# Attention phase: probability-times-value accumulation rescheduled to one key block per unit, issued in two column parts, with its evacuation moved earlier

A Trainium2 kernel in raw Bass, reviewed for correctness before it was run.

## The reference

~~~python
import numpy as np
import jax
import jax.numpy as jnp
def _softmax(x, axis=-1):
    return jax.nn.softmax(x, axis=axis)
def _gelu(x):
    return jax.nn.gelu(x, approximate=True)
def _silu(x):
    return jax.nn.silu(x)
def _sigmoid(x):
    return jax.nn.sigmoid(x)
def _layernorm(x, axis=-1, eps=1e-05):
    m = jnp.mean(x, axis=axis, keepdims=True)
    v = jnp.var(x, axis=axis, keepdims=True)
    return (x - m) / jnp.sqrt(v + eps)
def _scatter_add(tgt, idx, src, axis=0):
    return tgt.at[idx].add(src)
def _segment_sum(src, seg, n):
    return jax.ops.segment_sum(src, seg, n)
kernel_name = 'mk_seq_preln_d1_jaxref_r8_403096'
def setup_inputs(seed: int=0):
    np.random.seed(seed)
    _w = jnp.asarray
    def _L0_attn_setup():
        import jax, jax.numpy as jnp
        import numpy as np
        import math
        B, S, E, H = (2, 256, 128, 8)
        Dh = E // H
        def _pos_encoding(s, e):
            pos = jnp.arange(s, dtype=jnp.float32)[:, None]
            div = jnp.exp(jnp.arange(0, e, 2, dtype=jnp.float32) * (-math.log(10000.0) / e))
            pe = jnp.zeros((s, e), jnp.float32)
            pe = pe.at[:, 0::2].set(jnp.sin(pos * div))
            pe = pe.at[:, 1::2].set(jnp.cos(pos * div))
            return pe
        def _rel_shift(ps):
            b, h, s1, s2 = ps.shape
            padded = jnp.pad(ps, ((0, 0), (0, 0), (0, 0), (1, 0)))
            return padded.reshape(b, h, s2 + 1, s1)[:, :, 1:, :].reshape(b, h, s1, s2)
        def _forward(inputs, ln_gamma, ln_beta, Wq, bq, Wk, bk, Wv, bv, Wp, u_bias, v_bias, Wo, bo):
            b, s, e = inputs.shape
            mu = inputs.mean(-1, keepdims=True)
            var = inputs.var(-1, keepdims=True)
            xn = (inputs - mu) / jnp.sqrt(var + 1e-05) * ln_gamma + ln_beta
            xh = xn.reshape(b, s, H, Dh)
            q = xh @ Wq + bq
            k = xh @ Wk + bk
            v = xh @ Wv + bv
            pe = _pos_encoding(s, e).reshape(s, H, Dh)
            p = pe @ Wp
            content = jnp.einsum('bqhd,bkhd->bhqk', q + u_bias, k)
            pos_score = jnp.einsum('bqhd,khd->bhqk', q + v_bias, p)
            pos_score = _rel_shift(pos_score)
            score = (content + pos_score) / jnp.sqrt(jnp.float32(e))
            attn = jax.nn.softmax(score, axis=-1)
            ctx = jnp.einsum('bhqk,bkhd->bqhd', attn, v).reshape(b, s, e)
            return ctx @ Wo + bo
        key = jax.random.key(seed)
        ks = jax.random.split(key, 9)
        g = lambda k, shp: jax.random.normal(k, shp, jnp.float32) * 0.02
        return {'inputs': jax.random.normal(ks[0], (B, S, E), jnp.float32), 'ln_gamma': jnp.ones((E,), jnp.float32), 'ln_beta': jnp.zeros((E,), jnp.float32), 'Wq': g(ks[1], (Dh, Dh)), 'bq': jnp.zeros((Dh,), jnp.float32), 'Wk': g(ks[2], (Dh, Dh)), 'bk': jnp.zeros((Dh,), jnp.float32), 'Wv': g(ks[3], (Dh, Dh)), 'bv': jnp.zeros((Dh,), jnp.float32), 'Wp': g(ks[4], (Dh, Dh)), 'u_bias': g(ks[5], (H, Dh)), 'v_bias': g(ks[6], (H, Dh)), 'Wo': g(ks[7], (E, E)), 'bo': jnp.zeros((E,), jnp.float32)}
    _L0_attn_in = _L0_attn_setup()
    def _L0_ffn_setup():
        import jax, jax.numpy as jnp
        import numpy as np
        SQRT_2_PI = 0.7978845608028654
        GELU_COEF = 0.044715
        LN_EPS = 1e-06
        TOP_K = 2
        def gelu_kernel(x):
            inner = SQRT_2_PI * (x + GELU_COEF * x ** 3)
            return 0.5 * x * (1.0 + jnp.tanh(inner))
        key = jax.random.key(seed)
        ks = jax.random.split(key, 8)
        B, S, D, F, E = (2, 256, 128, 512, 8)
        s = lambda d: 1.0 / np.sqrt(d)
        return {'x': jax.random.normal(ks[0], (B, S, D), jnp.float32), 'Wr1': jax.random.normal(ks[1], (D, D // 2), jnp.float32) * s(D), 'br1': jnp.zeros((D // 2,), jnp.float32), 'ln_scale': jnp.ones((D // 2,), jnp.float32), 'ln_bias': jnp.zeros((D // 2,), jnp.float32), 'Wr2': jax.random.normal(ks[2], (D // 2, E), jnp.float32) * s(D // 2), 'br2': jnp.zeros((E,), jnp.float32), 'W1': jax.random.normal(ks[3], (E, D, 2 * F), jnp.float32) * s(D), 'b1': jnp.zeros((E, 2 * F), jnp.float32), 'W2': jax.random.normal(ks[4], (E, F, D), jnp.float32) * s(F), 'b2': jnp.zeros((E, D), jnp.float32)}
    _L0_ffn_in = _L0_ffn_setup()
    _d = {'L0_attn_inputs': _L0_attn_in['inputs'], 'L0_attn_ln_gamma': _L0_attn_in['ln_gamma'], 'L0_attn_ln_beta': _L0_attn_in['ln_beta'], 'L0_attn_Wq': _L0_attn_in['Wq'], 'L0_attn_bq': _L0_attn_in['bq'], 'L0_attn_Wk': _L0_attn_in['Wk'], 'L0_attn_bk': _L0_attn_in['bk'], 'L0_attn_Wv': _L0_attn_in['Wv'], 'L0_attn_bv': _L0_attn_in['bv'], 'L0_attn_Wp': _L0_attn_in['Wp'], 'L0_attn_u_bias': _L0_attn_in['u_bias'], 'L0_attn_v_bias': _L0_attn_in['v_bias'], 'L0_attn_Wo': _L0_attn_in['Wo'], 'L0_attn_bo': _L0_attn_in['bo'], 'L0_ffn_Wr1': _L0_ffn_in['Wr1'], 'L0_ffn_br1': _L0_ffn_in['br1'], 'L0_ffn_ln_scale': _L0_ffn_in['ln_scale'], 'L0_ffn_ln_bias': _L0_ffn_in['ln_bias'], 'L0_ffn_Wr2': _L0_ffn_in['Wr2'], 'L0_ffn_br2': _L0_ffn_in['br2'], 'L0_ffn_W1': _L0_ffn_in['W1'], 'L0_ffn_b1': _L0_ffn_in['b1'], 'L0_ffn_W2': _L0_ffn_in['W2'], 'L0_ffn_b2': _L0_ffn_in['b2']}
    _x0 = _d['L0_attn_inputs']
    _d['L0_attn_inputs'] = jax.random.normal(jax.random.fold_in(jax.random.key(seed), 1), (8, 1024, 128), dtype=_x0.dtype)
    del _x0
    return _d
def reference(L0_attn_inputs, L0_attn_ln_gamma, L0_attn_ln_beta, L0_attn_Wq, L0_attn_bq, L0_attn_Wk, L0_attn_bk, L0_attn_Wv, L0_attn_bv, L0_attn_Wp, L0_attn_u_bias, L0_attn_v_bias, L0_attn_Wo, L0_attn_bo, L0_ffn_Wr1, L0_ffn_br1, L0_ffn_ln_scale, L0_ffn_ln_bias, L0_ffn_Wr2, L0_ffn_br2, L0_ffn_W1, L0_ffn_b1, L0_ffn_W2, L0_ffn_b2):
    def _L0_attn_ref(inputs, ln_gamma, ln_beta, Wq, bq, Wk, bk, Wv, bv, Wp, u_bias, v_bias, Wo, bo):
        import jax, jax.numpy as jnp
        import numpy as np
        import math
        B, S, E, H = (2, 256, 128, 8)
        Dh = E // H
        def _pos_encoding(s, e):
            pos = jnp.arange(s, dtype=jnp.float32)[:, None]
            div = jnp.exp(jnp.arange(0, e, 2, dtype=jnp.float32) * (-math.log(10000.0) / e))
            pe = jnp.zeros((s, e), jnp.float32)
            pe = pe.at[:, 0::2].set(jnp.sin(pos * div))
            pe = pe.at[:, 1::2].set(jnp.cos(pos * div))
            return pe
        def _rel_shift(ps):
            b, h, s1, s2 = ps.shape
            padded = jnp.pad(ps, ((0, 0), (0, 0), (0, 0), (1, 0)))
            return padded.reshape(b, h, s2 + 1, s1)[:, :, 1:, :].reshape(b, h, s1, s2)
        def _forward(inputs, ln_gamma, ln_beta, Wq, bq, Wk, bk, Wv, bv, Wp, u_bias, v_bias, Wo, bo):
            b, s, e = inputs.shape
            mu = inputs.mean(-1, keepdims=True)
            var = inputs.var(-1, keepdims=True)
            xn = (inputs - mu) / jnp.sqrt(var + 1e-05) * ln_gamma + ln_beta
            xh = xn.reshape(b, s, H, Dh)
            q = xh @ Wq + bq
            k = xh @ Wk + bk
            v = xh @ Wv + bv
            pe = _pos_encoding(s, e).reshape(s, H, Dh)
            p = pe @ Wp
            content = jnp.einsum('bqhd,bkhd->bhqk', q + u_bias, k)
            pos_score = jnp.einsum('bqhd,khd->bhqk', q + v_bias, p)
            pos_score = _rel_shift(pos_score)
            score = (content + pos_score) / jnp.sqrt(jnp.float32(e))
            attn = jax.nn.softmax(score, axis=-1)
            ctx = jnp.einsum('bhqk,bkhd->bqhd', attn, v).reshape(b, s, e)
            return ctx @ Wo + bo
        return _forward(inputs, ln_gamma, ln_beta, Wq, bq, Wk, bk, Wv, bv, Wp, u_bias, v_bias, Wo, bo)
    def _L0_ffn_ref(x, Wr1, br1, ln_scale, ln_bias, Wr2, br2, W1, b1, W2, b2):
        import jax, jax.numpy as jnp
        import numpy as np
        SQRT_2_PI = 0.7978845608028654
        GELU_COEF = 0.044715
        LN_EPS = 1e-06
        TOP_K = 2
        def gelu_kernel(x):
            inner = SQRT_2_PI * (x + GELU_COEF * x ** 3)
            return 0.5 * x * (1.0 + jnp.tanh(inner))
        E = W1.shape[0]
        h = jnp.einsum('bsd,dk->bsk', x, Wr1) + br1
        mu = jnp.mean(h, axis=-1, keepdims=True)
        var = jnp.mean((h - mu) ** 2, axis=-1, keepdims=True)
        h = (h - mu) * jax.lax.rsqrt(var + LN_EPS) * ln_scale + ln_bias
        h = gelu_kernel(h)
        router_logits = jnp.einsum('bsk,ke->bse', h, Wr2) + br2
        routing_probs = jax.nn.softmax(router_logits, axis=-1)
        top_k_probs, top_k_indices = jax.lax.top_k(routing_probs, TOP_K)
        top_k_probs = top_k_probs / jnp.sum(top_k_probs, axis=-1, keepdims=True)
        expert_mask = jnp.sum(jax.nn.one_hot(top_k_indices, E, dtype=x.dtype) * top_k_probs[..., None], axis=-2)
        output = jnp.zeros_like(x)
        for e in range(E):
            x12 = jnp.einsum('bsd,df->bsf', x, W1[e]) + b1[e]
            x1, x2 = jnp.split(x12, 2, axis=-1)
            g = x1 * gelu_kernel(x2)
            y = jnp.einsum('bsf,fd->bsd', g, W2[e]) + b2[e]
            output = output + y * expert_mask[:, :, e][:, :, None]
        return output
    x = L0_attn_inputs
    x = x + _L0_attn_ref(_layernorm(x, axis=-1), L0_attn_ln_gamma, L0_attn_ln_beta, L0_attn_Wq, L0_attn_bq, L0_attn_Wk, L0_attn_bk, L0_attn_Wv, L0_attn_bv, L0_attn_Wp, L0_attn_u_bias, L0_attn_v_bias, L0_attn_Wo, L0_attn_bo)
    x = x + _L0_ffn_ref(_layernorm(x, axis=-1), L0_ffn_Wr1, L0_ffn_br1, L0_ffn_ln_scale, L0_ffn_ln_bias, L0_ffn_Wr2, L0_ffn_br2, L0_ffn_W1, L0_ffn_b1, L0_ffn_W2, L0_ffn_b2)
    return x
_drawn_inputs = setup_inputs
def setup_inputs(seed=0):
    import zlib
    import numpy as np
    out = dict(_drawn_inputs(seed))
    spreads = {'L0_attn_ln_gamma': (1.0, 0.6),
     'L0_attn_ln_beta': (0.0, 0.585),
     'L0_attn_bq': (0.0, 0.8),
     'L0_attn_bk': (0.0, 2.0),
     'L0_attn_bv': (0.0, 0.1),
     'L0_attn_bo': (0.0, 0.1),
     'L0_ffn_br1': (0.0, 0.1),
     'L0_ffn_ln_scale': (1.0, 0.2),
     'L0_ffn_ln_bias': (0.0, 0.1),
     'L0_ffn_br2': (0.0, 0.1),
     'L0_ffn_b1': (0.0, 0.1),
     'L0_ffn_b2': (0.0, 0.1)}
    factors = {'L0_attn_Wq': 8.0,
     'L0_attn_Wk': 8.0,
     'L0_attn_Wv': 5.541,
     'L0_attn_Wp': 46.883,
     'L0_attn_u_bias': 26.954,
     'L0_attn_v_bias': 173.546}
    for name, (base, spread) in spreads.items():
        noise = np.random.default_rng([zlib.crc32(name.encode()), seed]).standard_normal(out[name].shape)
        drawn = base * np.exp(spread * noise) if base else spread * noise
        out[name] = jnp.asarray(drawn.astype(out[name].dtype))
    for name, factor in factors.items():
        out[name] = (out[name] * factor).astype(out[name].dtype)
    return out
~~~

## The kernel before

This version passed the check below.

Parts that the change does not touch are left out, as marked.

~~~python
from contextlib import ExitStack
import concourse.bass as bass
from concourse import mybir
F32, F32R, BF16 = mybir.dt.float32, mybir.dt.float32r, mybir.dt.bfloat16
I32, U32 = mybir.dt.int32, mybir.dt.uint32
ALU = mybir.AluOpType
ACT = mybir.ActivationFunctionType
AX = mybir.AxisListType
B, S, E, H = 8, 1024, 128, 8
D = E // H
P = 128
NB = S // P
SCALE = float(E) ** -0.5
LN_EPS = 1e-5
FAR = -1.0e30
HALF = 512
HPB = S // HALF
S1U = NB * HPB + HPB
S2U = NB + 1
S1_BUFS = 3
RING = 4
LATE = 2
SLOTS = 4
AHEAD = 2
FEAT = 2 * D
KROWS = 3 * FEAT
MROW = KROWS
STK = 6 * 16
STRIPS = 4
VW = 32
RH = 64
NX = 8
TOPK = 2
F = 512
ROUTER_EPS = 1e-6
TOKENS = B * S
HALVES = 2
ROWS = HALVES * P
REGION = TOKENS + ROWS
ROW = E + 4
TILES = TOPK * TOKENS // ROWS + NX
TABLE = TILES + 4
TURNS = 4
FIRST = 1
CHUNKS = F // P
GELU_IN, GELU_CUBE = 0.7978845608028654, 0.044715
ADD_N = HALVES * 16
# ... lines 48 to 51 left out
def attention_phase(nc, dram, keep):
    ctx = ExitStack()
    with ctx:
        def sb(name, shape, dt=F32):
            return ctx.enter_context(nc.sbuf_tensor(name, shape, dt))
        def pb(name, shape):
            return ctx.enter_context(nc.psum_tensor(name, shape, F32))
        def sem(name):
            return ctx.enter_context(nc.semaphore(name))
# ... lines 61 to 79 left out
        xn = sb("xn", [P, NB, E])
        parts = {n: (sb(n + "_h", [P, S], F32R), sb(n + "_l", [P, S], F32R)) for n in ("c", "k", "gl", "gu")}
        QL, QU, K = keep["stacks"]
        parts["pe"] = (QL[:, SLOTS - 1, :], QU[:, SLOTS - 1, :])
        prob = [keep["b2"]] + [sb(f"prob{i}", [P, S]) for i in range(1, RING)]
        upper_diag = [sb(f"upper_diag{i}", [P, S]) for i in range(2)]
        ctxp = sb("ctxp", [P, S // STRIPS])
        ctx_all = sb("ctx_all", [P, NB, H, D + 1])
        vext = sb("vext", [P, NB, H, D + 1])
        held = sb("held", [P, NB, H, D])
        vsh = sb("vsh", [P, NB, H, D])
# ... lines 91 to 115 left out
        passed, changed, padi = sb("passed", [1, TABLE]), sb("changed", [1, TABLE - 2]), sb("padi", [1, NX], I32)
        padrow = prob[1][:, 0:HALVES * ROW].rearrange("p (a r) -> p a r", r=ROW)
        past, used = (prob[i][:, 0:TABLE * (NX - 1)].rearrange("p (t e) -> p t e", e=NX - 1) for i in (2, 3))
        pA = [pb(f"pA{i}", [P, HALF]) for i in range(S1_BUFS)]
        pB, pC = pb("pB", [P, S]), pb("pC", [P, S // STRIPS])
        pM, pE = pb("pM", [P, HALF]), pb("pE", [P, HALF])
        d_w, d_cst, d_x, d_res, d_x2 = sem("weights_in"), sem("constants_in"), sem("x_in"), sem("residual_in"), sem("x2_out")
# ... lines 123 to 125 left out
        mrow_in = [sem(f"mrow_in{i}") for i in range(2)]
        s2_ready, p_exp, p_mask, pv_done = sem("s2_ready"), sem("p_exp"), sem("p_mask"), sem("pv_done")
        diag_masked, lower_masked = sem("upper_diagonals_masked"), sem("lower_diagonal_masked")
        ctx_evac, psup_done = sem("ctx_evac"), sem("psup_done")
        m_ready, m_done, w_ready, w_done = sem("m_ready"), sem("m_done"), sem("w_ready"), sem("w_done")
        e_ready, e_done, hi_done = sem("e_ready"), sem("e_done"), sem("hi_done")
        ln, low_done, pos, norm, rs_done, res_done = (sem(n) for n in ("ln", "low_done", "positions", "norm", "rs_done", "residual_biased"))
        placed, moved = sem("head_values_placed"), sem("values_shifted")
        upper, swapped = sem("upper_form_ready"), sem("r_swapped")
        stk, stored = [sem(f"stk{i}") for i in range(SLOTS)], sem("operands_stored")
# ... lines 136 to 138 left out
        r_pos, scattered, copied_out, going_out = sem("router_places"), sem("rows_scattered"), sem("rows_copied_out"), sem("rows_going_out")
        t_dve, set_pad, t_pad = sem("t_dve"), sem("set_pad"), sem("t_pad")
        pe_stored, first_stored = sem("positions_stored"), [sem(f"first_operands_stored{i}") for i in range(2)]
        block = ctx.enter_context(nc.Block())
        LN_N, LOW_N, POS_N, NORM_N, HI_N, RS_N = 3 * NB, 8, 8, 6, 8, 4
        E_AT = [1, 2, 4, 6, 7, 8, 9, 10]
        E_N, PIECES = E_AT[-1], len(E_AT)
        M_AT = {"row 1": ((0, 3),), "context 7": ((0, 5),), "turn 0": ((1, 0),), "turn 1": ((1, 2),), "out 0": ((1, 5),), "out 1": ((1, 7),),
                "row 3": ((2, 3),), "context 1": ((2, 5),), "row 4": ((3, 1),), "rows 0": ((3, 3),), "rows 1": ((3, 5),), "context 2": ((3, 7),),
                "row 5": ((4, 1),), "hidden": ((4, 3), (4, 5)), "context 3": ((4, 7),), "fold": ((5, 3),), "context 4": ((5, 5),), "logits": ((6, 2),),
                "context 5": ((6, 5),), "ranks": ((7, 0),), "row 8": ((7, 3),), "context 6": ((7, 5),)}
        W_AT = {"row 2": ((1, 3),), "context 0": ((1, 5),), "values 0": ((4, 5), (4, 7)), "row 6": ((5, 0),), "values 1": ((5, 5), (5, 7)),
                "row 7": ((6, 0),), "super": ((6, 3), (6, 5))}
        PLACES_AT = ((7, 1), (7, 4), (7, 6))
        ACT_OUT = {"row 1": (0, 4), "turn 0": (1, 1), "turn 1": (1, 4), "row 2": (1, 4), "context 0": (1, 6), "row 3": (2, 4), "context 1": (2, 6),
                   "rows 0": (3, 4), "rows 1": (3, 6), "context 2": (3, 8), "values 0": (4, 8), "context 3": (4, 8), "row 6": (5, 1), "fold": (5, 4),
                   "context 4": (5, 6), "values 1": (5, 8), "row 7": (6, 1), "context 5": (6, 6), "context 6": (7, 6)}
        DVE_OUT = {"context 7": (0, 6), "out 0": (1, 6), "out 1": (2, 0), "row 4": (3, 2), "row 5": (4, 2), "hidden": (4, 6), "logits": (6, 4),
                   "super": (6, 6), "ranks": PLACES_AT[0], "row 8": (7, 4)}
        PROJECT_AT = {4: ((0, 0), (0, 2)), 5: ((0, 5), (0, 7)), 6: ((2, 0), (2, 2)), 7: ((2, 5), (2, 7)),
                      0: ((6, 7),), 1: ((7, 0),), 2: ((7, 2), (7, 3)), 3: ((7, 5), (7, 7))}
        PROJECT_OUT = {4: (0, 4), 5: (0, 8), 6: (2, 4), 7: (2, 8), 0: (6, 8), 1: (7, 1), 2: (7, 4), 3: (7, 8)}
        EARLY = 4
        ROW_0_AT = (1, 5)
        UPPER_AT, UPPER_OUT = (((3, 2), (3, 3)), ((3, 7), (4, 0))), ((3, 4), (4, 1))
        SPLITS = (("c", 0), ("c", 1), ("k", 0), ("k", 1), ("gu", 0), ("gl", 0), ("gl", 1), ("gu", 1))
        HIGH_AT = {(0, 1): 0, (1, 6): 1, (2, 6): 2, (3, 1): 3, (3, 6): 5, (3, 8): 6}
        LOW_AT = {(1, 2): 0, (2, 3): 1, (2, 7): 2, (3, 2): 3, (3, 6): 4, (4, 1): 5, (4, 3): 6, (4, 4): 7}
        POSITIONS_AT = ((1, 1), (1, 4), (1, 8), (2, 1), (2, 4), (2, 6), (5, 4), (5, 6))
        NORMALIZE_AT = (1, 4, 6, 6, 6, 8)
        CONTEXT_OUT_AT, LN_STATS_AT = 4, {1: (0, 1, 2), 4: (3, 4), 6: (5,), 8: (6, 7, 8)}
        LN_AT = ((4, 6), (4, 6), (4, 6), (5, 1), (5, 1), (5, 6), (6, 1), (6, 1))
        RSTD_AT = ((3, 2), (3, 4), (3, 5), (3, 7))
        RESIDUAL_AT, LAST_HEADS_AT, FIRST_HEADS_AT = ((7, 1), (7, 4)), (0, 6), (6, 4)
        STATS_AT, AGGREGATE_AT, APPLY_AT, ROOT_AT = ((2, 1), (2, 4)), (2, 6), ((3, 0), (3, 1), (3, 3), (3, 4)), (2, 7)
        HIDDEN_AT, HIDDEN_ROOT_AT, NORM_HIDDEN_AT = ((4, 6), (4, 7)), (4, 8), ((5, 1), (5, 2))
        CUBE_AT, TANH_AT, GELU_AT, TOP_AT, EXP_AT = (5, 6), (5, 8), (6, 1), ((6, 4), (6, 6), (6, 7), (6, 8)), (7, 1)
        SCATTER_AT = ((0, 1), (0, 4), (0, 6), (0, 8), (1, 6), (3, 1), (3, 6), (3, 8), (4, 4), (4, 6), (5, 1), (5, 8), (6, 1), (6, 4), (6, 6), (6, 8))
        SCAT_N = 16 * len(SCATTER_AT)
        RLN_N, RLN_STATS = 3 * NB + 1, 2 * NB
        RHID_N, RTOP_N, RTOP_DLT, RPOS_N = 3 * NB, 2 * NB + 5, 2 * NB + 1, 8
        D_R, SET_R = 16 * 3, 16
        M_PRO, M_N, W_N = 5, len(M_AT), len(W_AT)
        M_IDX, W_IDX = ({name: n for n, name in enumerate(at)} for at in (M_AT, W_AT))
        LAST = {name: n for n, name in enumerate(("context 7", "turn 0", "turn 1", "rows 0", "rows 1", "hidden", "fold", "logits", "ranks"))}
        def m_at(b, name):
            return b * M_N + M_PRO + (LAST if isinstance(b, int) else M_IDX)[name]
        def w_at(b, name):
            return b * W_N + W_IDX[name]
        PLACES = {"c": ((0, 0), (1, 0)), "k": ((2, 0),), "gl": ((0, 1),), "gu": ((1, 1),)}
        ST_N = 16 * 4 * sum(len(p) for p in PLACES.values())
        STORE_AT = {2: ("c",), 3: ("k",), 4: ("gl", "gu")}
        READY = {"c": 2, "k": 4, "gl": 7, "gu": 8}
        PAIRS_AT = {1: (-1, 6), 4: (0, 0), 6: (0, 2), 8: (0, 4)}
        FOUR, SIDE = H // 2, P // 2
        def stored_to(nb, op, low, row, side):
            return dram["operands"][bass.ds(nb % 2, 1), op, FOUR * side:FOUR * side + FOUR, 2 * low + row, :, :].rearrange("o h d s -> (o d) h s")
        def stored_from(name, low, side):
            return parts[name][low][SIDE * side:SIDE * side + SIDE, :].bitcast(F32)
        DVE_SET, DVE_BIAS, POOL_SET = 12, 10, 15
        D_W, D_CST = 16 * 8, 16 * 5
        EVEN, MOVED_N = P - 16, 48
        ORDER = (0, 1, 2, 3, 4, 5, 6, 7, 16, 8, 9, 10, 17, 11, 12, 13, 14, 15)
        def piece(n):
            qb, k0 = n // HPB, (n % HPB) * HALF
            return qb, k0, min(max(P * (qb + 1) - k0, 0), HALF)
        @block.sync
        def _(sp):
            sp.dma_start(xt[:, :, :], dram["x"][0].rearrange("(t p) e -> p t e", p=P)).then_inc(d_x, 16)
            for t, n in ((w_q, "wq"), (w_k, "wk"), (w_v, "wv"), (w_p, "wp"), (w_o, "wo")):
                sp.dma_start(t[:, :], dram[n]).then_inc(d_w, 16)
            sp.dma_start(cols[:, :], dram["cols"]).then_inc(d_w, 16)
            sp.dma_start(vu[:, :], dram["vu"]).then_inc(d_w, 16)
            sp.dma_start(bo_rows[:, :], dram["bo"].partition_broadcast(P)).then_inc(d_w, 16)
            for i, t in enumerate(rot):
                sp.dma_start(t[:, :], dram["rot"][i]).then_inc(d_cst, 16)
            sp.dma_start(to_upper[:, :], dram["to_upper"]).then_inc(d_cst, 16)
            sp.dma_start(g_lo[:, 0:S], dram["pe"]).then_inc(d_cst, 16)
            sp.dma_start(hsum[:, :], dram["hsum"]).then_inc(d_cst, 16)
            sp.dma_start(wr1[:, :], dram["wr1"]).then_inc(d_r, 16)
            sp.dma_start(r_cols[:, :], dram["r_cols"]).then_inc(d_r, 16)
            sp.dma_start(r_rows[:, :], dram["r_rows"].partition_broadcast(P)).then_inc(d_r, 16)
            def swap(nb):
                sp.wait_ge(e_done, nb * E_N + E_AT[5])
# ... lines 223 to 226 left out
            def stack(nb, h):
                s = h % SLOTS
                for op, dst in enumerate((QL, QU, K)):
                    split = FEAT if dst is K else 2 * FEAT
                    for lo, hi in ((0, split), (split, KROWS)):
                        sp.dma_start(dst[lo:hi, s, :].bitcast(F32),
                                     dram["operands"][bass.ds(nb % 2, 1), op, h % H, 0:(hi - lo) // D, :, :].rearrange("o g d s -> (o g) d s")).then_inc(stk[s], 16)
            def maximum_row(h):
                s = h % SLOTS
# ... lines 236 to 279 left out
            with batches(nc, sp) as b:
                for h in range(H):
# ... lines 282 to 301 left out
                    if h == 3:
                        sp.wait_ge(m_ready, m_at(b, "turn 1") + 1)
                        sp.wait_ge(placed, b * 2 + 2)
                        for lo, hi in ((0, EVEN), (EVEN, P - 1)):
                            sp.dma_start(vsh[lo:hi, :, :, :], held[lo + 1:hi + 1, :, :, :]).then_inc(moved, 16)
                        sp.dma_start(vsh[P - 1:P, 0:NB - 1, :, :], held[0:1, 1:NB, :, :]).then_inc(moved, 16)
                    for name in STORE_AT.get(h, ()):
# ... lines 309 to 354 left out
        def _(po):
# ... lines 356 to 358 left out
            po.memset(cmask[:, :, :], 0.0).then_inc(set_pool, 1)
            po.memset(vext[:, :, :, :], 0.0).then_inc(set_pool, 1)
            for i in range(1, RING):
                po.memset(prob[i][:, :], 1.0).then_inc(set_pool, 1)
            po.memset(mhalf[:, :], -0.5).then_inc(set_pool, 1)
            po.wait_ge(set_pool, 9)
# ... lines 365 to 372 left out
            po.affine_select(out=lmask[:, 8 * P:8 * P + 1], in_=lmask[:, 8 * P:8 * P + 1], compare_op=ALU.not_equal, fill=FAR, base=1 - P,
                             pattern=[[0, 1]], channel_multiplier=1).then_inc(set_pool, 1)
            po.memset(vext[:, :, :, D:D + 1], 1.0).then_inc(set_pool, 1)
            def rstd(nb, i):
                at = nb * RS_N
# ... lines 378 to 467 left out
            with batches(nc, po) as b:
                for h in range(H):
                    for u in range(S2U):
# ... lines 471 to 478 left out
                        else:
                            kb = u - 1
                            if kb > 0:
                                po.memset(prob[kb % RING][0:1, P * kb - 1:P * kb], 0.0)
                            p = prob[kb % RING][:, P * kb:P * kb + P]
                            po.affine_select(out=p, in_=p, compare_op=ALU.is_ge, fill=0.0, base=0,
                                             pattern=[[1, P]], channel_multiplier=-1).then_inc(lower_masked, 1)
                            po.wait_ge(lower_masked, b * (H * NB) + h * NB + kb + 1)
                            if kb == 0:
                                po.wait_ge(diag_masked, b * H + h + 1)
                            po.tensor_tensor(p, p, upper_diag[h % 2][:, P * kb:P * kb + P], ALU.add).then_inc(p_mask, 1)
                        if (h, u) in RESIDUAL_AT:
                            residual(b + 1, RESIDUAL_AT.index((h, u)))
# ... lines 492 to 509 left out
        def _(pe):
            pe.wait_ge(set_pool, POOL_SET)
            pe.sem_inc(s2_ready, 1)
            pe.sem_inc(pv_done, LATE)
            def project(nb, j, part=0, parts=1):
                first = nb == 0 if isinstance(nb, int) else False
                dst = (pE, *pA)[j % 4] if first else pE
                if j == 0:
                    pe.wait_ge(ln, (nb + 1) * LN_N)
                if part == 0 and not first:
                    pe.wait_ge(e_done, nb * E_N + (E_AT[j - 1] if j else 0))
                elif part == 0 and j >= 2:
                    pe.wait_ge(e_done, E_AT[max(j - 4, j % 2 + (2 if j >= 4 else 0))])
                if j < 2:
                    for t in range(4):
                        mm = pe.transpose(dst[:, P * t:P * t + P], xn[:, 4 * j + t, :], ident[:, :])
                else:
                    w, src = ((w_q, xnT), (w_p, qv), (w_k, xnT))[j // 2 - 1]
                    lo, hi = HALF * part // parts, HALF * (part + 1) // parts
                    at = HALF * (j % 2)
                    mm = pe.matmul(dst[:, lo:hi], w[:, :], src[:, at + lo:at + hi], start=True, stop=True)
                if part == parts - 1:
                    mm.then_inc(e_ready, 1)
            def upper_form(half, dst, part=0, parts=1):
                lo, hi = HALF * part // parts, HALF * (part + 1) // parts
                c = HALF * half + 1
                return pe.matmul(dst[:, lo:hi], to_upper[:, :], g_lo[:, c + lo:c + hi], start=True, stop=True)
            def super_scores(part=0, parts=1):
                for blk in range(NB * part // parts, NB * (part + 1) // parts):
                    mm = pe.matmul((pM if parts == 1 else pE)[:, H * blk:H * blk + H], t2[:, P * blk:P * blk + P], hsum[:, :], start=True, stop=True)
                return mm
            def values(half, dst, part=0, parts=1):
                for t in range(4 * part // parts, 4 * (part + 1) // parts):
                    c = P * (4 * half + t)
                    mm = pe.matmul(dst[:, P * t:P * t + P], xnT[:, c:c + P], w_v[:, :], start=True, stop=True)
# ... lines 545 to 548 left out
            def context_turned(b, h, dst):
                pe.wait_ge(ctx_evac, b * H + h + 2)
                for i in range(S // STRIPS // P):
                    mm = pe.transpose(dst[:, P * i:P * i + P], ctxp[:, P * i:P * i + P], ident[:, :])
                return mm
            def first_pass(b, h, n):
                s = h % SLOTS
                if n == 0:
                    pe.wait_ge(stk[s], b * (2 * STK) + (h // SLOTS + 1) * STK)
                if not (isinstance(b, int) and h == 0 and n < S1_BUFS):
                    pe.wait_ge(s1_read, b * (H * S1U) + h * S1U + n - S1_BUFS + 1)
                dst = pA[n % S1_BUFS]
                n = ORDER[n]
                if n < NB * HPB:
                    qb, k0, low = piece(n)
                    q = slice(P * qb, P * qb + P)
                    if low > 0:
                        mm = pe.matmul(dst[:, 0:low], QL[0:KROWS, s, q], K[0:KROWS, s, k0:k0 + low], start=True, stop=True)
                    if low < HALF:
                        mm = pe.matmul(dst[:, low:HALF], QU[0:KROWS, s, q], K[0:KROWS, s, k0 + low:k0 + HALF], start=True, stop=True)
                else:
                    for i in range(4):
                        q = slice(P * (4 * (n % 2) + i), P * (4 * (n % 2) + i) + P)
                        mm = pe.matmul(dst[:, P * i:P * i + P], QU[0:KROWS, s, q], K[0:KROWS, s, q], start=True, stop=True)
                mm.then_inc(s1_ready, 1)
            def second_pass(b, h, u, half):
                s = h % SLOTS
                if u == 0 and half == 0:
                    pe.wait_ge(mrow_in[h % 2], b * (H * 16) + (h // 2 + 1) * 32)
                pe.wait_ge(p_exp, HPB * (b * (H * S2U) + h * S2U + u) + half + 1)
                r, q0 = MROW + 1, HALF * half
                if u > 0:
                    kb = u - 1
                    k = slice(P * kb, P * kb + P)
                    up = min(max(P * kb - q0, 0), HALF)
                    if up > 0:
                        mm = pe.matmul(pB[:, q0:q0 + up], K[0:r, s, k], QU[0:r, s, q0:q0 + up], start=True, stop=True)
                    if up < HALF:
                        mm = pe.matmul(pB[:, q0 + up:q0 + HALF], K[0:r, s, k], QL[0:r, s, q0 + up:q0 + HALF], start=True, stop=True)
                else:
                    for k0 in range(q0, q0 + HALF, P):
                        k = slice(k0, k0 + P)
                        mm = pe.matmul(pB[:, k], K[0:r, s, k], QU[0:r, s, k], start=True, stop=True)
                mm.then_inc(s2_ready, 1)
            def context(b, h, kb):
                quarter = S // STRIPS
                pe.wait_ge(p_mask, b * (H * NB) + h * NB + kb + 1 + LATE)
                if kb == 0:
                    pe.wait_ge(ctx_evac, b * H + h + 1)
                if kb == 0 and h in (0, H // 2):
                    pe.wait_ge(placed, b * 2 + (1 if h == 0 else 2))
                for strip in range(STRIPS):
                    mm = pe.matmul(pC[VW * strip:VW * strip + D + 1, :], vext[:, kb, h % H, :], prob[kb % RING][:, quarter * strip:quarter * strip + quarter],
                                   start=(kb == 0), stop=(kb == NB - 1), skip_group_check=True)
                mm.then_inc(pv_done, 1)
            for j in range(2):
                project(0, j)
            pe.wait_ge(d_w, D_W)
            pe.wait_ge(set_dve, DVE_BIAS)
            for j in range(2, PIECES):
                project(0, j)
            pe.matmul(pM[:, 0:E], bv_wide[:, :], w_o[:, :], start=True, stop=True).then_inc(m_ready, 1)
            pe.wait_ge(d_cst, D_CST)
            pe.wait_ge(e_done, E_N)
            pe.wait_ge(pos, 6)
            for half in range(2):
                upper_form(half, (pE, pA[0])[half]).then_inc(upper, 1)
            pe.wait_ge(m_done, 1)
            pe.wait_ge(pos, POS_N)
            super_scores().then_inc(m_ready, 1)
            for i in range(2):
                pe.wait_ge(m_done, 2 + i)
                values(i, pM).then_inc(m_ready, 1)
            pe.wait_ge(low_done, LOW_N)
            for h in range(AHEAD):
                for n in range(S1U):
                    first_pass(0, h, n)
                    if h == 0 and n % 4 == 3 and n // 4 < EARLY:
                        project(1, n // 4)
                    if (h, n) == ROW_0_AT:
                        pe.wait_ge(m_done, 4)
                        row_of_maxima(0, 0, pM).then_inc(m_ready, 1)
            pe.wait_ge(set_r, 1)
            def turn_context(half, dst):
                for t in range(4):
# ... lines 634 to 660 left out
            def router_ranks(b, dst):
# ... lines 662 to 666 left out
                return mm
            def small_piece(b, name, part, parts):
                kind, which = name.split()[0], int(name.split()[-1]) if " " in name else 0
                dst = pE if name in W_AT else pM
                if part == 0 and name in M_AT:
                    pe.wait_ge(m_done, m_at(b, name))
                elif part == 0 and name == "row 2":
                    pe.wait_ge(e_done, (b + 1) * E_N + E_AT[5])
                elif part == 0 and name == "values 0":
                    pe.wait_ge(low_done, (b + 1) * LOW_N + LOW_N)
                elif part == 0:
                    pe.wait_ge(w_done, w_at(b, name))
                if kind == "row":
                    mm = row_of_maxima(b, which, dst)
                elif kind == "context":
                    mm = context_turned(b, (which + 1) % H - 1, dst)
                elif kind == "turn":
                    if which == 0:
                        pe.wait_ge(norm, b * NORM_N + NORM_N)
                    mm = turn_context(which, dst)
                elif kind == "out":
                    mm = project_out(which, dst)
                elif kind == "rows":
                    mm = router_rows(b, which, dst)
                elif name == "hidden":
                    mm = router_hidden(range(NB * part // parts, NB * (part + 1) // parts), dst)
                elif name == "fold":
                    mm = router_fold(b, dst)
                elif name == "logits":
                    mm = router_logits(b, dst)
                elif name == "ranks":
                    mm = router_ranks(b, dst)
                elif name == "super":
                    if part == 0:
                        pe.wait_ge(pos, b * POS_N + 2 * POS_N)
                    mm = super_scores(part, parts)
                else:
                    mm = values(which, dst, part, parts)
                if part == parts - 1:
                    mm.then_inc(w_ready if name in W_AT else m_ready, 1)
            for j in range(0, P, VW):
                pe.matmul(pC[j:j + VW, :], ident[:, 0:VW], prob[1][:, 0:S // STRIPS], start=True, stop=False, skip_group_check=True)
            with batches(nc, pe, 0) as b:
                for h in range(H):
                    for u in range(S2U):
                        second_pass(b, h, u, 0)
                        first_pass(b, h + AHEAD, 2 * u)
                        second_pass(b, h, u, 1)
                        first_pass(b, h + AHEAD, 2 * u + 1)
                        if u in PAIRS_AT:
                            back, kb = PAIRS_AT[u]
                            context(b, h + back, kb)
                            context(b, h + back, kb + 1)
                        for name, places in (*M_AT.items(), *W_AT.items()):
                            if (h, u) in places:
                                small_piece(b, name, places.index((h, u)), len(places))
                        for j, places in PROJECT_AT.items():
                            if (h, u) in places:
                                if (j, places.index((h, u))) == (6, 0):
                                    pe.wait_ge(w_done, w_at(b, "context 0") + 1)
                                if j == 0:
                                    pe.wait_ge(w_done, w_at(b, "super") + 1)
                                project(b + (2 if j < EARLY else 1), j, places.index((h, u)), len(places))
                        for half, places in enumerate(UPPER_AT):
                            if (h, u) == places[0]:
                                if half == 0:
                                    pe.wait_ge(e_done, (b + 1) * E_N + E_N)
                                    pe.wait_ge(pos, (b + 1) * POS_N + 6)
                                else:
                                    pe.wait_ge(low_done, (b + 1) * LOW_N + SPLITS.index(("gu", 0)) + 1)
                                upper_form(half, pE, 0, 2)
                            if (h, u) == places[1]:
                                upper_form(half, pE, 1, 2).then_inc(upper, 1)
            for kb in range(NB - LATE, NB):
                context(B, -1, kb)
            pe.wait_ge(m_done, m_at(B, "context 7"))
            context_turned(B, -1, pM).then_inc(m_ready, 1)
            pe.wait_ge(norm, (B + 1) * NORM_N)
            pe.wait_ge(m_done, m_at(B, "turn 0"))
            turn_context(0, pM).then_inc(m_ready, 1)
            pe.wait_ge(e_done, (B + 1) * E_N + E_AT[EARLY - 1])
            turn_context(1, pE).then_inc(m_ready, 1)
            pe.wait_ge(s1_read, (B * H + AHEAD) * S1U)
# ... lines 750 to 761 left out
        def _(act):
# ... lines 763 to 767 left out
            def evacuate(nb, j):
                act.wait_ge(e_ready, nb * PIECES + j + 1)
                half = slice(HALF * (j % 2), HALF * (j % 2) + HALF)
                src = (pE, *pA)[j % 4] if isinstance(nb, int) and nb == 0 else pE
                if j < 2:
                    act.activation(xnT[:, half], src[:, :], ACT.Identity, bias=cols[:, 1:2], scale=cols[:, 0:1]).then_inc(e_done, 1)
# ... lines 774 to 780 left out
            def high(nb, n):
# ... lines 782 to 787 left out
                cut = slice(HALF * half, HALF * half + HALF)
                act.activation(parts[name][0][:, cut], src[:, cut], ACT.Copy).then_inc(hi_done, 1)
            def upper_high(nb, half, src):
                act.wait_ge(upper, nb * 2 + half + 1)
                act.activation(parts["gu"][0][:, HALF * half:HALF * half + HALF], src[:, :], ACT.Copy).then_inc(hi_done, 1)
            def copied(name, src, done):
                half = int(name[-1])
# ... lines 795 to 804 left out
            def context_placed(h, src, done):
                act.activation(ctx_all[:, :, h, :].rearrange("p (c i) d -> p i c d", c=STRIPS),
                               src[:, 0:S // STRIPS].rearrange("p (i c w) -> p i c w", c=STRIPS, w=VW)[:, :, :, 0:D + 1], ACT.Copy).then_inc(done, 1)
            def normalized(nb, t):
                if t == 0:
                    act.wait_ge(rs_done, nb * RS_N + RS_N)
                act.activation(xn[:, t, :], xt[:, t, :], ACT.Identity, bias=rs[:, 3, t:t + 1], scale=rs[:, 2, t:t + 1]).then_inc(ln, 1)
            def values_placed(heads):
                act.activation(vext[:, :, heads, 0:D], held[:, :, heads, :], ACT.Copy).then_inc(placed, 1)
            def fold(b, src):
                act.wait_ge(m_ready, m_at(b, "fold") + 1)
# ... lines 816 to 824 left out
            def context_out(b, h):
                act.wait_ge(pv_done, b * (H * NB) + (h + 1) * NB + 2 * LATE)
                act.activation(ctxp[:, :], pC[:, :], ACT.Copy).then_inc(ctx_evac, 1)
            for j in range(PIECES):
                evacuate(0, j)
# ... lines 830 to 843 left out
            with batches(nc, act) as b:
                for h in range(H):
                    for u in range(S2U):
                        n = h * S2U + u
                        if u == CONTEXT_OUT_AT:
                            context_out(b, h - 1)
                        act.wait_ge(s2_ready, HPB * (b * (H * S2U) + n) + 2)
                        if u > 0:
                            act.wait_ge(pv_done, b * (H * NB) + h * NB + u)
                        p = prob[(u - 1) % RING] if u > 0 else upper_diag[h % 2]
                        act.activation(p[:, 0:HALF], pB[:, 0:HALF], ACT.Exp, scale=SCALE).then_inc(p_exp, 1)
                        act.wait_ge(s2_ready, HPB * (b * (H * S2U) + n) + 3)
                        act.activation(p[:, HALF:S], pB[:, HALF:S], ACT.Exp, scale=SCALE).then_inc(p_exp, 1)
                        for name, place in ACT_OUT.items():
# ... lines 858 to 860 left out
                            if name == "values 0":
                                act.wait_ge(placed, b * 2 + 2)
                                act.wait_ge(moved, b * MOVED_N + 64)
                            if name == "fold":
# ... lines 865 to 909 left out
        def _(v):
# ... lines 911 to 925 left out
            def low(nb, n):
# ... lines 927 to 929 left out
                v.wait_ge(hi_done, nb * HI_N + n + 1)
                v.tensor_tensor(parts[name][1][:, cut], src, parts[name][0][:, cut].bitcast(F32), ALU.subtract).then_inc(low_done, 1)
            def super_out(src, done):
                v.tensor_tensor(acc[:, :, :, 3], src[:, 0:NB * H].rearrange("p (n h) -> p h n", h=H), cmask[:, :, :], ALU.add).then_inc(done, 1)
# ... lines 934 to 960 left out
            def context_placed(h, src, done):
                v.tensor_copy(ctx_all[:, :, h % H, :].rearrange("p (c i) d -> p i c d", c=STRIPS),
                              src[:, 0:S // STRIPS].rearrange("p (i c w) -> p i c w", c=STRIPS, w=VW)[:, :, :, 0:D + 1]).then_inc(done, 1)
            def normalized(b, i):
                pq = psup[:, :, :].rearrange("p h n -> p n h")
# ... lines 966 to 1119 left out
            v.wait_ge(d_cst, D_CST)
            v.tensor_copy(parts["pe"][0][:, :], g_lo[:, 0:S]).then_inc(set_dve, 1)
            v.wait_ge(set_dve, 11)
            v.tensor_tensor(parts["pe"][1][:, :], g_lo[:, 0:S], parts["pe"][0][:, :].bitcast(F32), ALU.subtract).then_inc(set_dve, 1)
            v.wait_ge(set_dve, DVE_SET)
            v.wait_ge(set_pool, POOL_SET)
# ... lines 1126 to 1165 left out
            with batches(nc, v) as b:
                for h in range(H):
                    for u in range(S2U):
# ... lines 1169 to 1173 left out
                        if h == 0 and u in NORMALIZE_AT:
                            for i, at in enumerate(NORMALIZE_AT):
                                if at == u and i == 1:
                                    v.wait_ge(m_done, b * M_N + M_PRO)
                                if at == u and i == 2:
                                    v.wait_ge(m_done, m_at(b, "context 7") + 1)
                                if at == u:
                                    normalized(b, i)
# ... lines 1182 to 1206 left out
                    maxima(b, h + AHEAD)
            v.wait_ge(m_ready, m_at(B, "context 7") + 1)
            context_placed(H - 1, pM, m_done)
            v.wait_ge(m_done, m_at(B, "context 7") + 1)
            for i in range(NORM_N):
                normalized(B, i)
# ... lines 1213 to 1305 left out
def att_layout(i):
# ... lines 1307 to 1315 left out
    return {"x": a["inputs"][:B], "wq": diag(a["Wq"])[:, order], "wk": diag(a["Wk"])[:, order], "wv": diag(a["Wv"]), "wp": diag(a["Wp"].T)[order][:, order],
            "wo": a["Wo"], "cols": np.stack([a["ln_gamma"], a["ln_beta"], np.tile(a["bq"], H)[order], np.tile(a["bk"], H)[order], np.tile(a["bv"], H)], 1),
            "vu": np.stack([a["v_bias"].reshape(-1), a["u_bias"].reshape(-1)], 1)[order],  "bo": a["bo"],
            "rot": rot, "to_upper": to_upper, "pe": pe, "hsum": hsum}
def expert_tensors(nc, ctx):
    def sb(name, shape, dt=F32):
        return ctx.enter_context(nc.sbuf_tensor(name, shape, dt))
    with ExitStack() as same_room:
        stacks = [same_room.enter_context(nc.sbuf_tensor(n, [P, SLOTS, S], F32R)) for n in ("QL", "QU", "K")]
# ... lines 1325 to 1330 left out
def expert_phase(nc, dram, keep):
    ctx = ExitStack()
    with ctx:
        def sb(name, shape, dt=F32):
            return ctx.enter_context(nc.sbuf_tensor(name, shape, dt))
        def pb(name, shape):
            return ctx.enter_context(nc.psum_tensor(name, shape, F32))
        def sem(name):
            return ctx.enter_context(nc.semaphore(name))
# ... lines 1340 to 1359 left out
        STEPS = TILES // TURNS
# ... lines 1361 to 1547 left out
def kernel(**inputs):
# ... lines 1549 to 1553 left out
    dram = {k: nc.dram_tensor("in_" + k, v.shape, F32, kind="ExternalInput").ap() for k, v in arrays.items()}
    dram["x2s"] = nc.dram_tensor("out", [B + 1, S, E], F32, kind="ExternalOutput").ap()
    dram["out"] = dram["x2s"].rearrange("b s e -> (b s) e")
    dram["operands"] = nc.dram_tensor("split_operands", [2, 3, H, 4, D, S], F32).ap()
    dram["xs"] = nc.dram_tensor("routed_rows", [NX * REGION, ROW], F32).ap()
# ... lines 1559 to 1564 left out
~~~

## The change

The change spreads the context matmuls evenly over the TensorE stream. Units 1, 4, 6 and 8 used to issue two key blocks each; now every unit except 2 issues one, and the four strip matmuls are cut into two 128-column parts placed after each half of the second pass. This gives TensorE work while it would otherwise wait for the exponentials. With the last key block of a head finished in unit 1, ScalarE can copy the context out at unit 2 instead of unit 4, which frees `pC` for key block 0 at unit 3.

~~~diff
--- before.py
+++ after.py
@@ -165,9 +165,9 @@
         HIGH_AT = {(0, 1): 0, (1, 6): 1, (2, 6): 2, (3, 1): 3, (3, 6): 5, (3, 8): 6}
         LOW_AT = {(1, 2): 0, (2, 3): 1, (2, 7): 2, (3, 2): 3, (3, 6): 4, (4, 1): 5, (4, 3): 6, (4, 4): 7}
         POSITIONS_AT = ((1, 1), (1, 4), (1, 8), (2, 1), (2, 4), (2, 6), (5, 4), (5, 6))
         NORMALIZE_AT = (1, 4, 6, 6, 6, 8)
-        CONTEXT_OUT_AT, LN_STATS_AT = 4, {1: (0, 1, 2), 4: (3, 4), 6: (5,), 8: (6, 7, 8)}
+        CONTEXT_OUT_AT, LN_STATS_AT = 2, {1: (0, 1, 2), 4: (3, 4), 6: (5,), 8: (6, 7, 8)}
         LN_AT = ((4, 6), (4, 6), (4, 6), (5, 1), (5, 1), (5, 6), (6, 1), (6, 1))
         RSTD_AT = ((3, 2), (3, 4), (3, 5), (3, 7))
         RESIDUAL_AT, LAST_HEADS_AT, FIRST_HEADS_AT = ((7, 1), (7, 4)), (0, 6), (6, 4)
         STATS_AT, AGGREGATE_AT, APPLY_AT, ROOT_AT = ((2, 1), (2, 4)), (2, 6), ((3, 0), (3, 1), (3, 3), (3, 4)), (2, 7)
@@ -188,9 +188,9 @@
         PLACES = {"c": ((0, 0), (1, 0)), "k": ((2, 0),), "gl": ((0, 1),), "gu": ((1, 1),)}
         ST_N = 16 * 4 * sum(len(p) for p in PLACES.values())
         STORE_AT = {2: ("c",), 3: ("k",), 4: ("gl", "gu")}
         READY = {"c": 2, "k": 4, "gl": 7, "gu": 8}
-        PAIRS_AT = {1: (-1, 6), 4: (0, 0), 6: (0, 2), 8: (0, 4)}
+        CONTEXT_AT = {0: (-1, 6), 1: (-1, 7), 3: (0, 0), 4: (0, 1), 5: (0, 2), 6: (0, 3), 7: (0, 4), 8: (0, 5)}
         FOUR, SIDE = H // 2, P // 2
         def stored_to(nb, op, low, row, side):
             return dram["operands"][bass.ds(nb % 2, 1), op, FOUR * side:FOUR * side + FOUR, 2 * low + row, :, :].rearrange("o h d s -> (o d) h s")
         def stored_from(name, low, side):
@@ -589,19 +589,22 @@
                     for k0 in range(q0, q0 + HALF, P):
                         k = slice(k0, k0 + P)
                         mm = pe.matmul(pB[:, k], K[0:r, s, k], QU[0:r, s, k], start=True, stop=True)
                 mm.then_inc(s2_ready, 1)
-            def context(b, h, kb):
+            def context(b, h, kb, part=0, parts=1):
                 quarter = S // STRIPS
-                pe.wait_ge(p_mask, b * (H * NB) + h * NB + kb + 1 + LATE)
-                if kb == 0:
-                    pe.wait_ge(ctx_evac, b * H + h + 1)
-                if kb == 0 and h in (0, H // 2):
-                    pe.wait_ge(placed, b * 2 + (1 if h == 0 else 2))
+                if part == 0:
+                    pe.wait_ge(p_mask, b * (H * NB) + h * NB + kb + 1 + LATE)
+                    if kb == 0:
+                        pe.wait_ge(ctx_evac, b * H + h + 1)
+                    if kb == 0 and h in (0, H // 2):
+                        pe.wait_ge(placed, b * 2 + (1 if h == 0 else 2))
+                lo, hi = quarter * part // parts, quarter * (part + 1) // parts
                 for strip in range(STRIPS):
-                    mm = pe.matmul(pC[VW * strip:VW * strip + D + 1, :], vext[:, kb, h % H, :], prob[kb % RING][:, quarter * strip:quarter * strip + quarter],
+                    mm = pe.matmul(pC[VW * strip:VW * strip + D + 1, lo:hi], vext[:, kb, h % H, :], prob[kb % RING][:, quarter * strip + lo:quarter * strip + hi],
                                    start=(kb == 0), stop=(kb == NB - 1), skip_group_check=True)
-                mm.then_inc(pv_done, 1)
+                if part == parts - 1:
+                    mm.then_inc(pv_done, 1)
             for j in range(2):
                 project(0, j)
             pe.wait_ge(d_w, D_W)
             pe.wait_ge(set_dve, DVE_BIAS)
@@ -710,14 +713,15 @@
                 for h in range(H):
                     for u in range(S2U):
                         second_pass(b, h, u, 0)
                         first_pass(b, h + AHEAD, 2 * u)
+                        if u in CONTEXT_AT:
+                            back, kb = CONTEXT_AT[u]
+                            context(b, h + back, kb, 0, 2)
                         second_pass(b, h, u, 1)
                         first_pass(b, h + AHEAD, 2 * u + 1)
-                        if u in PAIRS_AT:
-                            back, kb = PAIRS_AT[u]
-                            context(b, h + back, kb)
-                            context(b, h + back, kb + 1)
+                        if u in CONTEXT_AT:
+                            context(b, h + back, kb, 1, 2)
                         for name, places in (*M_AT.items(), *W_AT.items()):
                             if (h, u) in places:
                                 small_piece(b, name, places.index((h, u)), len(places))
                         for j, places in PROJECT_AT.items():
~~~

## The check

The check is the build for the chip, then a run in the instruction-level simulator with its race detector on. The run must end, and the outputs must be finite and agree with the reference within bounds. The ways it can end:

A. it passes
B. a data race: two accesses to the same memory (SBUF, PSUM or DRAM) that nothing orders, a PSUM bank conflict among them
C. a semaphore race: a wait that different increments can meet, or an increment or clear that is not ordered with a wait and can change what the wait sees
D. deadlock or hang: instructions wait on each other for ever, whether the build finds the cycle, the simulator stops, or the run times out
E. NaN or inf turns up in an output or on the way
F. wrong values: finite, but they differ from the reference by more than the check allows
G. a read of memory that was never written or still holds another tile's data, or an access out of bounds
H. the build refuses the kernel: no space, an operand or instruction that the hardware rules do not allow, or a check of the builder such as low-precision accumulation
I. the chip stops the program with an error

## The review, before the run

**Accumulation in `pC` (least trusted).** Before the change, each strip of a key block was one matmul over all 256 columns. The strips start at partitions 0, 32, 64 and 96, so each lies in its own quadrant and `start=(kb == 0)` cleared only its own strip's bits.

Now each strip has two matmuls, on columns 0:128 and 128:256, and both carry `start=(kb == 0)`. `pC` is `[P, S // STRIPS]`, 256 fp32 or 1 KiB per partition. Both parts therefore lie in the same 2 KiB bank and, for a given strip, in the same quadrant. The Trainium skill's page "PSUM — Partial Sum Buffer" states that a starting matmul clears the written-bits of the whole bank over the quadrants it writes, whichever columns it writes, and leaves the data alone.

The trace for one strip is:
- Unit 3, `context(b, h, 0, 0, 2)`: clears the bits, writes columns 0:128 and sets their bits.
- Unit 3, `context(b, h, 0, 1, 2)`: clears the bits of all columns, writes 128:256 and sets only those.
- Unit 4, kb=1, part 0, no start: columns 0:128 have clear bits, so it overwrites them and key block 0 is lost. Part 1 adds correctly.
- kb=2 to 7: both parts accumulate.

Half of all queries (the first 128 of every 256) therefore lose keys 0 to 127, in every head and batch. The denominator is the ones column of `vext` in the same matmul, so it loses the same block. The result is a finite softmax over 896 keys, not a NaN. The scores have a spread of a few units, so the missing block often carries much of the weight. The error passes through `Wo` into the residual and the top-2 routing. `skip_group_check=True` keeps the group check from complaining. A start flag on part 0 only would let part 1 overwrite through clear bits.

**`pv_done` counts.** The increment is on part 1 only, so there is still one per key block. After (h, kb) the count is b·64 + 8h + kb + 5, including the initial 2 and the two dummy contexts. The exponential of unit u waits for b·64 + 8h + u, which is kb = u−5, the previous user of the same `prob` slot in a ring of 4. Safe.

**`context_out` at unit 2.** It waits for b·64 + 8(h+1) + 4 with h−1 passed in. That count is met after key block 7, part 1, in TensorE unit 1. TensorE reaches that point needing only exponentials of unit 0 and earlier. No cycle.

**`ctx_evac` before key block 0.** Part 0 at unit 3 waits for b·8 + h + 1, and ScalarE delivers this at unit 2 of the same head. Part 1 follows on the same engine. No bank conflict on `pC`.

**`ctxp` reuse.** Every `context n` transpose is issued at units 5 or 7, before the unit-1 matmul whose `pv_done` the next copy waits for. Safe.

**`p_mask`.** Block kb is consumed at unit kb+3 and masked by GpSimd at unit kb+1. The wait now comes mid-unit, but the lag is still two units. The visible GpSimd duties need no TensorE work that late. The dummy blocks wait for 1 and 2, as before.

**`vext` and `placed`.** Heads 4 to 7 are replaced at (0, 6), after head 7's last read at (0, 1); heads 0 to 3 at (6, 4), after their reads end at (4, 1). Safe.

**Indices and coverage.** `CONTEXT_AT` covers kb 0 to 7 once. Unit 2 skips both calls, so `back` and `kb` are never stale. The epilogue uses `parts=1` for kb 6 and 7 without start. The two column ranges meet at 128 in both `pC` and `prob`. No new unwritten read.

**Space.** `pA` 3, `pB` 2, `pC`, `pM` and `pE` 1 each: 8 banks, unchanged.

Chances: A 8%, B 2%, C 1%, D 4%, E 1%, F 81%, G 1%, H 1%, I 1%.

Forecast: F.

## The result

The version gave wrong values.

~~~text
output 0 (8, 1024, 128): relative error 2.549e-02 (under 2e-2 is asked for); farthest at (7, 887, 74): 0.0710301399230957 for 1.7099237442016602
~~~

## The repair

A later version passed the same check. Against the failing version:

~~~diff
--- before.py
+++ after.py
@@ -708,25 +708,23 @@
                 if part == parts - 1:
                     mm.then_inc(w_ready if name in W_AT else m_ready, 1)
             for j in range(0, P, VW):
                 pe.matmul(pC[j:j + VW, :], ident[:, 0:VW], prob[1][:, 0:S // STRIPS], start=True, stop=False, skip_group_check=True)
             with batches(nc, pe, 0) as b:
                 for h in range(H):
                     for u in range(S2U):
                         second_pass(b, h, u, 0)
                         first_pass(b, h + AHEAD, 2 * u)
-                        if u in CONTEXT_AT:
-                            back, kb = CONTEXT_AT[u]
-                            context(b, h + back, kb, 0, 2)
                         second_pass(b, h, u, 1)
                         first_pass(b, h + AHEAD, 2 * u + 1)
                         if u in CONTEXT_AT:
-                            context(b, h + back, kb, 1, 2)
+                            back, kb = CONTEXT_AT[u]
+                            context(b, h + back, kb)
                         for name, places in (*M_AT.items(), *W_AT.items()):
                             if (h, u) in places:
                                 small_piece(b, name, places.index((h, u)), len(places))
                         for j, places in PROJECT_AT.items():
                             if (h, u) in places:
                                 if (j, places.index((h, u))) == (6, 0):
                                     pe.wait_ge(w_done, w_at(b, "context 0") + 1)
                                 if j == 0:
                                     pe.wait_ge(w_done, w_at(b, "super") + 1)
~~~

## Which parts matter

Each of these was run through the same check:

- only the part of the repair at lines 723 to 723 (from `context(b, h + back, kb, 1, 2)`) of the failing version: passed the check

## Why

**The fault.** The failing version cuts each strip's matmul into two column parts but keeps the flag as it was: `start=(kb == 0)`. With `quarter` = 256 and `parts` = 2, the parts write columns 0:128 and 128:256 of `pC`. That is 1 KiB per partition, so both parts share one 2 KiB bank. For a given strip they also share one 32-partition quadrant (`VW * strip` = 0, 32, 64, 96, 17 rows each). A starting matmul clears the written-bits of the whole bank over the quadrants it writes and keeps the data (the Trainium skill, "PSUM — Partial Sum Buffer").

For each head and strip, in code order:
1. Unit 3, part 0 of key block 0 writes columns 0:128 and sets their bits.
2. Unit 3, part 1 of key block 0 starts again. It clears the bits of all columns and sets only 128:256.
3. Unit 4, part 0 of key block 1 has no start. It finds clear bits in 0:128 and overwrites key block 0.
4. Later blocks add normally.

The first 128 of every 256 queries lose keys 0 to 127 from the value sum and from the ones column. The result is finite but wrong: relative error 2.549e-02 against 2e-2. The farthest element is at query 887. It lies in strip 3 at column 887 − 768 = 119, inside the damaged half. One position is weak evidence, since half of all queries qualify.

**The repair.** It drops the two-part calls and issues `context(b, h + back, kb)` after the second half of the unit. Each strip then has one starting matmul per head over all 256 columns, so nothing is cleared between two writes of one group. That removes the cause.

**The run of one part.** Replacing line 723 alone passed. The mid-unit call `context(b, h + back, kb, 0, 2)` then remains. For key block 0 the full call starts over all columns and rewrites what part 0 wrote, so the block survives. For later blocks the full call adds columns 0:128 a second time; only key blocks 6 and 7 of the last head, issued after the loop, escape this. `pv_done` still rises once per block, because part 0 of two does not increment it.

By this arithmetic, columns 0:128 hold block 0 once and blocks 1 to 7 twice. With w the share of block 0 in the ones column and its other part 1 − w, the error in the context shrinks from w(a − r) to w(1 − w)/(2 − w)·(a − r), at most half. Here a and r are the two parts' means, and the super-diagonal term that the kernel handles apart is not counted. If the output error shrank in proportion, it would be at most about 1.3e-02, half of 2.549e-02, which agrees with a pass. So that part brings the error under the bound but by this count does not cure it. The removal of the mid-unit call, which the check did not need, completes the cure.

That run also shows that the rest of the change does not by itself fail the check. `CONTEXT_OUT_AT` at 2, the `CONTEXT_AT` schedule and the mid-unit wait on `p_mask` were all still in place when it passed.

**A smaller repair, not run.** `start=(kb == 0 and part == 0)` would keep the split: part 0 clears the bank's bits, and part 1 finds clear bits and overwrites.

**Not settled.** No error figure is printed for the passing runs, so the halving is not measured. Whether the gap of more than 1.6 at the farthest element comes from a changed expert choice is also not shown.

## On a chip

Yes: the Trainium skill's page "PSUM — Partial Sum Buffer" reports as measured on trn2 that a second starting matmul in the same bank and quadrant makes the first group's next matmul overwrite its partial sum, with no error raised. The chip would return the same kind of silently wrong attention output. The kernel was not run on a chip in anything shown.

## The review in hindsight

The forecast and the cause were right. The deciding step was to place both parts in one bank and quadrant and then follow the bits: "clears the bits of all columns, writes 128:256 and sets only those", so that key block 1 overwrites block 0.

The flaw is in the size. "The scores have a spread of a few units, so the missing block often carries much of the weight" was stated without arithmetic. The reported error is 2.549e-02 against 2e-2, only about a quarter over the bound. The reference adds the attention result to a residual, `x = x + _L0_attn_ref(...)`, which damps a wrong context. A related accumulation, which by count still weights block 0 at half, passed. The step from wrong sums to a failed check was therefore thinner than the 81% suggests.

The review also said the result is a softmax over 896 keys; the separately handled super-diagonal term was not considered there.

## What to carry to other kernels

When a matmul with a start flag is split along its columns, check whether the pieces share a PSUM bank and quadrant: each start clears the bits of the whole bank there, including those of the piece just written. On trn2, where the pieces' accumulation groups are open at once, one cure is to keep the start on the first matmul issued in that bank and quadrant and let the others, on disjoint columns, overwrite through clear bits. A pass under a tolerance does not prove that the sums are right: here a version that by count adds seven of eight key blocks twice in half the columns passed. Count what each column receives.
